# A change to a kernel

A Trainium2 kernel in Tile for eight cores. Each change is traced through the code before it is run; then its result is given, and at the end why.

## The inputs

From the reference program:

~~~python
kernel_name = 'mk_flamingo_gated_d1_seqx_r8_f744bf'
~~~

The reference program's inputs, by name, type and shape, before any split over the cores:

~~~text
x: bfloat16 [32, 128, 128]
ctx_1024: bfloat16 [32, 128, 128]
g_xattn: bfloat16 [1]
g_ffn: bfloat16 [1]
L0_xattn_W_q: bfloat16 [16, 128, 8]
L0_xattn_W_k: bfloat16 [16, 128, 8]
L0_xattn_W_v: bfloat16 [16, 128, 8]
L0_xattn_W_o: bfloat16 [128, 128]
L0_xattn_b_o: bfloat16 [128]
L0_ffn_W1: bfloat16 [512, 128]
L0_ffn_b1: bfloat16 [512]
L0_ffn_W2: bfloat16 [128, 512]
L0_ffn_b2: bfloat16 [128]
~~~

## The kernel

This version passes the check below.

~~~python
import concourse.bass as bass
import concourse.tile as tile
from concourse import mybir
from concourse.libnrt import get_dma_mask_from_physical, logical_to_physical_core_id
BF16 = mybir.dt.bfloat16
F32 = mybir.dt.float32
ACT = mybir.ActivationFunctionType
ALU = mybir.AluOpType
AX = mybir.AxisListType
NB = 4
S = 128
D = 128
H = 16
DK = 8
EPS = 1e-5
SCALE = 1.0 / 8.0**0.5
def input_shard_spec():
    eight = ("core_a", "core_b", "hbm")
    return {"x": (eight, None, None), "ctx_1024": (eight, None, None)}
def kernel(tc: tile.TileContext, ins: dict, outs: list) -> None:
    nc = tc.nc
    x, ctx = ins["x"], ins["ctx_1024"]
    out = outs[0]
    Pool = mybir.EngineType.Pool
    SP = mybir.EngineType.SP
    PE, DVE, ACTE = mybir.EngineType.PE, mybir.EngineType.DVE, mybir.EngineType.Activation
    with (
        tc.sbuf_pool(name="const", bufs=1) as const,
        tc.sbuf_pool(name="work", bufs=2) as work,
        tc.psum_pool(name="ps_s", bufs=2) as ps_s,
        tc.psum_pool(name="ps_m", bufs=2) as ps_m,
        tc.psum_pool(name="ps_1", bufs=1) as ps_1,
        tc.manual_schedule(engines={PE, DVE, ACTE, Pool}),
    ):
        def bank(shape, dt, name):
            return ps_m.tile(shape, dt, name=name, tag="m")
        xr = const.tile([S, NB, D], BF16, name="xr")
        cr = const.tile([128, 4, D], BF16, name="cr")
        wn3 = [const.tile([16, D * DK], BF16, name=f"w{n}") for n in "qkv"]
        w3 = [ins[f"L0_xattn_W_{n}"].rearrange("h d k -> h (d k)") for n in "qkv"]
        gt = const.tile([128, 2], BF16, name="gt")
        w1n = const.tile([128, 4, D], BF16, name="w1n")
        w2n = const.tile([128, 512], BF16, name="w2n")
        won = const.tile([128, 128], BF16, name="won")
        bo = const.tile([1, 128], BF16, name="bo")
        b1 = const.tile([4, 128], BF16, name="b1")
        b2 = const.tile([1, 128], BF16, name="b2")
        nc.gpsimd.dma_start(out=cr[:], in_=ctx.rearrange("b (q i) d -> (b q) i d", i=4))
        nc.sync.dma_start(out=xr[:, 0, :], in_=x[0])
        nc.sync.dma_start(out=wn3[0][:], in_=w3[0])
        nc.sync.dma_start(out=wn3[1][:], in_=w3[1])
        nc.sync.dma_start(out=xr[:, 1:NB, :], in_=x[1:NB].rearrange("b s d -> s b d"))
        nc.sync.dma_start(out=wn3[2][:], in_=w3[2])
        nc.sync.dma_start(out=w1n[:], in_=ins["L0_ffn_W1"].rearrange("(c p) d -> p c d", p=128))
        nc.sync.dma_start(out=w2n[:], in_=ins["L0_ffn_W2"][:, :])
        nc.sync.dma_start(out=won[:], in_=ins["L0_xattn_W_o"][:, :])
        nc.sync.dma_start(out=gt[:, 0:1], in_=ins["g_xattn"][:].partition_broadcast(128))
        nc.sync.dma_start(out=gt[:, 1:2], in_=ins["g_ffn"][:].partition_broadcast(128))
        nc.sync.dma_start(out=bo[:], in_=ins["L0_xattn_b_o"][:].unsqueeze(0))
        nc.sync.dma_start(out=b1[:], in_=ins["L0_ffn_b1"][:].rearrange("(c p) -> c p", c=4))
        nc.sync.dma_start(out=b2[:], in_=ins["L0_ffn_b2"][:].unsqueeze(0))
        ones = const.tile([128, 128], BF16, name="ones")
        nc.vector.memset(ones[:], 1.0)
        warm = const.tile([128, 1], F32, name="warm")
        nc.vector.memset(warm[:], 0.0)
        nc.scalar.activation(warm[:], warm[:], ACT.Exp)
        nhalf = const.tile([128, NB], F32, name="nhalf")
        nc.vector.memset(nhalf[:], -0.5)
        onesf = const.tile([128, 128], F32, name="onesf")
        nc.vector.memset(onesf[:], 1.0)
        ident = const.tile([128, 128], BF16, name="ident")
        nc.gpsimd.affine_select(
            out=ident[:], in_=ones[:], compare_op=ALU.is_equal, fill=0.0,
            base=0, pattern=[[-1, 128]], channel_multiplier=1,
        )
        mk = const.tile([128, 4, 4], BF16, name="mk")
        nc.gpsimd.affine_select(
            out=mk[:], in_=ones[:, 0:16].rearrange("p (j g) -> p j g", j=4), compare_op=ALU.is_ge, fill=0.0,
            base=0, pattern=[[-8, 4], [-32, 4]], channel_multiplier=1,
        )
        nc.gpsimd.affine_select(
            out=mk[:], in_=mk[:], compare_op=ALU.is_ge, fill=0.0,
            base=7, pattern=[[8, 4], [32, 4]], channel_multiplier=-1,
        )
        mf = const.tile([128, 4], F32, name="mf")
        m4 = const.tile([128, 4, S], BF16, name="m4")
        sel4 = const.tile([4, 4, 128], BF16, name="sel4")
        vau = const.tile([128, NB, H, DK + 1], BF16, name="vau")
        spare = ps_s.tile([128, 2, 512], F32, name="spare", tag="s")
        def spin(n):
            for _ in range(n):
                nc.tensor.matmul(spare[:, 0, 0:128], ones[:], ones[:], start=True, stop=True)
        st1 = const.tile([128, NB, 6], F32, name="st1")
        mv1 = const.tile([128, NB, 2], F32, name="mv1")
        rs1 = const.tile([128, NB], F32, name="rs1")
        xn = const.tile([128, NB, D], BF16, name="xn")
        qbd = [const.tile([128, 4, S], BF16, name=f"qbd{b}") for b in range(NB)]
        def bn(st, src, b):
            nc.vector.bn_stats(st[:, b, :], src[:, b, :])
        def aggr(st, mv, b):
            nc.vector.bn_aggr(mv[:, b, :], st[:, b, :])
        def eps(mv, lo, hi):
            nc.vector.tensor_scalar(out=mv[:, lo:hi, 1], in0=mv[:, lo:hi, 1], scalar1=EPS, scalar2=None, op0=ALU.add)
        def rstd(rs, mv, lo, hi):
            nc.gpsimd.tensor_tensor(out=rs[:, lo:hi], in0=mv[:, lo:hi, 1], in1=nhalf[:, lo:hi], op=ALU.pow)
        def ln_apply(dst, src, b, mv, rs, eng=None):
            (eng or nc.vector).tensor_scalar(
                out=dst, in0=src, scalar1=mv[:, b, 0:1], scalar2=rs[:, b : b + 1],
                op0=ALU.subtract, op1=ALU.mult,
            )
        def tr(src, name):
            p = bank([128, 128], BF16, name)
            nc.tensor.transpose(p[:], src, ident[:])
            return p
        xnT = [const.tile([128, S], BF16, name=f"xnT{b}") for b in range(NB)]
        qs = {}
        def q_apply(b, eng=None):
            ln_apply(xn[:, b, :], xr[:, b, :], b, mv1, rs1, eng)
        def q_tr(b):
            qs[b] = tr(xn[:, b, :], "pxt")
        def q_copy(b):
            nc.vector.tensor_copy(xnT[b][:], qs[b][:])
        def q_mm(b):
            qs[b] = bank([128, S], F32, "pq")
            nc.tensor.matmul(qs[b][:], wt[0], xnT[b][:], start=True, stop=True)
        def q_mask(b, lo=0, hi=4):
            nc.vector.tensor_tensor(
                out=qbd[b][:, lo:hi], in0=qs[b][:].unsqueeze(1).to_broadcast([128, hi - lo, S]), in1=m4[:, lo:hi],
                op=ALU.mult,
            )
        wt3 = const.tile([128, 3, H, DK], BF16, name="wt3")
        wt = [wt3[:, i].rearrange("d h k -> d (h k)") for i in range(3)]
        def w_t(i, p):
            v = wn3[i][:].rearrange("w (d k) -> w k d", k=DK)
            for k in range(DK):
                nc.tensor.transpose(p[:, k, :], v[:, k, :], ident[0:16, 0:16])
        def w_copy(i, p):
            nc.scalar.copy(wt3[:, i], p[:].rearrange("d k h -> d h k"))
        def chunk_mask():
            nc.vector.tensor_copy(m4[:], mf[:].unsqueeze(2).to_broadcast([128, 4, S]))
        pT = const.tile([128, NB, H, S], BF16, name="pT")
        x1 = const.tile([128, NB, D], F32, name="x1")
        rec = const.tile([128, NB, H], F32, name="rec")
        units = {}
        def scores(u, cuts=1):
            b, gg = divmod(u, 2)
            ps = ps_s.tile([128, 2, 4, S], F32, name="ps", tag="s")
            units[u] = ps
            step = 4 // cuts
            for c in range(cuts):
                for i in range(2):
                    g = 2 * gg + i
                    js = slice(c * step, c * step + step)
                    nc.tensor.matmul(
                        ps[:, i, js], kT[32 * g : 32 * g + 32, b, :], qbd[b][32 * g : 32 * g + 32, js, :],
                        start=True, stop=True,
                    )
        def expu(u):
            b, gg = divmod(u, 2)
            nc.scalar.activation(
                pT[:, b, 8 * gg : 8 * gg + 8, :], units.pop(u)[:].rearrange("t i j s -> t (i j) s"), ACT.Exp, scale=SCALE
            )
        def pv_unit(u):
            b, gg = divmod(u, 2)
            for h in range(8 * gg, 8 * gg + 8):
                nc.tensor.matmul(po[:, b % 2, h, :], pT[:, b, h, :], vau[:, b, h, :], start=True, stop=True)
        os_ = [const.tile([128, H, DK], BF16, name=f"o{b}") for b in range(NB)]
        def norm(b, lo=0, hi=H):
            hs = slice(lo, hi)
            nc.vector.reciprocal(rec[:, b, hs], po[:, b % 2, hs, DK])
            nc.vector.tensor_tensor(
                out=os_[b][:, hs], in0=po[:, b % 2, hs, 0:DK],
                in1=rec[:, b, hs].unsqueeze(2).to_broadcast([128, hi - lo, DK]), op=ALU.mult,
            )
        oT = [const.tile([128, 128], BF16, name=f"oT{b}") for b in range(NB)]
        ot = {}
        def o_base(b):
            nc.tensor.matmul(x1p[:, b, :], ident[:], xr[:, b, :], start=True, stop=False)
            nc.tensor.matmul(x1p[:, b, :], ones[0:1, :], bog[:], start=False, stop=False)
        def o_tr(b):
            ot[b] = tr(os_[b][:].rearrange("s h k -> s (h k)"), "pot")
        def o_copy(b):
            nc.vector.tensor_copy(oT[b][:], ot[b][:])
        def o_mm(b):
            nc.tensor.matmul(x1p[:, b, :], oT[b][:], woT[:], start=False, stop=True)
        st2 = const.tile([128, NB, 6], F32, name="st2")
        mv2 = const.tile([128, NB, 2], F32, name="mv2")
        rs2 = const.tile([128, NB], F32, name="rs2")
        mine = [const.tile([128, D], BF16, name=f"mine{b}") for b in range(NB)]
        xT2 = [const.tile([128, S], BF16, name=f"xT2{b}") for b in range(NB)]
        hid = {}
        xn2 = [const.tile([128, D], BF16, name=f"xn2{b}") for b in range(NB)]
        f1t = {}
        def l_apply(b):
            ln_apply(xn2[b][:], x1p[:, b, :], b, mv2, rs2)
        def l_tr(b):
            f1t[b] = tr(xn2[b][:], "pxt2")
        def l_copy(b):
            nc.vector.tensor_copy(xT2[b][:], f1t[b][:])
        def keep(b):
            nc.scalar.copy(x1[:, b, :], x1p[:, b, :])
        def f1(b):
            ph = ps_s.tile([128, 4, S], F32, name="ph", tag="s")
            nc.tensor.matmul(ph[:], b1[:], sel4[:], start=True, stop=False)
            for c in range(4):
                nc.tensor.matmul(ph[:, c, :], w1T[:, c, :], xT2[b][:], start=False, stop=c == 3)
            hid[b] = ph
        def gelu(b):
            hT = work.tile([128, 4, S], BF16, name="hT")
            nc.scalar.activation(hT[:], hid[b][:], ACT.Gelu)
            hid[b] = hT
        def f2(b):
            pf = bank([128, D], F32, "pf")
            nc.tensor.matmul(pf[:], ones[0:1, :], b2[:], start=True, stop=False)
            for c in range(4):
                nc.tensor.matmul(pf[:], hid[b][:, c, :], w2T[:, c, :], start=False, stop=c == 3)
            hid[b] = pf
        def fin(b):
            nc.vector.scalar_tensor_tensor(
                out=mine[b][:], in0=hid[b][:], scalar=tg[:, 1:2], in1=x1[:, b, :], op0=ALU.mult, op1=ALU.add
            )
        wn = [w1n[:].rearrange("p c d -> p (c d)"), w2n[:]]
        rsum = const.tile([128, 2], F32, name="rsum")
        th = const.tile([128, 2], F32, name="th")
        nth = const.tile([128, 2], F32, name="nth")
        wT = [const.tile([128, 4, 128], BF16, name=f"wT{i}") for i in range(2)]
        w1T, w2T = wT
        pos = [const.tile([128, 512], BF16, name=f"pos{i}") for i in range(2)]
        neg = [const.tile([128, 512], BF16, name=f"neg{i}") for i in range(2)]
        nident = const.tile([128, 128], BF16, name="nident")
        def w_sum(i):
            nc.vector.tensor_reduce(rsum[:, i : i + 1], wn[i], AX.X, ALU.add, apply_absolute_value=True)
        def w_thr_mm(i):
            qs["t"] = bank([128, 1], F32, "pth")
            nc.tensor.matmul(qs["t"][:], onesf[:], rsum[:, i : i + 1], start=True, stop=True)
        def w_thr(i):
            c = slice(i, i + 1)
            nc.vector.tensor_scalar(
                out=th[:, c], in0=qs["t"][:], scalar1=0.5 / 65536.0, scalar2=0.5e-8, op0=ALU.mult, op1=ALU.max
            )
            nc.vector.tensor_scalar(out=nth[:, c], in0=th[:, c], scalar1=-1.0, scalar2=None, op0=ALU.mult)
        def w_pos(i, eng, lo=0, hi=512):
            eng.tensor_scalar(out=pos[i][:, lo:hi], in0=wn[i][:, lo:hi], scalar1=th[:, i : i + 1], scalar2=None, op0=ALU.is_gt)
        def w_neg(i, eng, lo=0, hi=512):
            eng.tensor_scalar(out=neg[i][:, lo:hi], in0=wn[i][:, lo:hi], scalar1=nth[:, i : i + 1], scalar2=None, op0=ALU.is_lt)
        def w_tr(i):
            for c in range(4):
                cs = slice(c * 128, c * 128 + 128)
                nc.tensor.matmul(pwt[:, i, c, :], pos[i][:, cs], ident[:], start=True, stop=False)
                nc.tensor.matmul(pwt[:, i, c, :], neg[i][:, cs], nident[:], start=False, stop=True)
        def w_out(i):
            nc.scalar.copy(wT[i][:], pwt[:, i])
        tg = const.tile([128, 2], F32, name="tg")
        woT = const.tile([128, 128], BF16, name="woT")
        bog = const.tile([1, 128], BF16, name="bog")
        def wo_tr():
            qs["o"] = tr(won[:], "pwo")
        def wo_prep():
            nc.vector.tensor_scalar(out=woT[:], in0=qs["o"][:], scalar1=tg[:, 0:1], scalar2=None, op0=ALU.mult)
            nc.vector.tensor_scalar(out=bog[:], in0=bo[:], scalar1=tg[0:1, 0:1], scalar2=None, op0=ALU.mult)
        V, G = nc.vector, nc.gpsimd
        nc.gpsimd.memset(vau[:, :, :, DK : DK + 1], 1.0)
        spin(15)
        bn(st1, xr, 0)
        aggr(st1, mv1, 0)
        eps(mv1, 0, 1)
        rstd(rs1, mv1, 0, 1)
        nc.vector.tensor_reduce(mf[:], mk[:], AX.X, ALU.add)
        chunk_mask()
        pwq = ps_1.tile([128, DK, 16], BF16, name="pwq", tag="po")
        w_t(0, pwq)
        w_copy(0, pwq)
        pc = ps_1.tile([128, 4, 128], BF16, name="pct", tag="x1")
        for i in range(4):
            nc.tensor.transpose(pc[:, i, :], cr[:, i, :], ident[:])
        cxT = const.tile([128, NB, 4, 32], BF16, name="cxT")
        nc.scalar.copy(cxT[:], pc[:].rearrange("d i (b q) -> d b i q", q=32))
        cxf = cxT[:].rearrange("d b i q -> d (b i q)")
        pwk = bank([128, DK, 16], BF16, "pwk")
        w_t(1, pwk)
        w_copy(1, pwk)
        q_apply(0)
        bn(st1, xr, 1)
        q_tr(0)
        aggr(st1, mv1, 1)
        q_copy(0)
        eps(mv1, 1, 2)
        rstd(rs1, mv1, 1, 2)
        bn(st1, xr, 2)
        q_mm(0)
        kT = const.tile([128, NB, S], BF16, name="kT")
        pk = ps_s.tile([128, NB, S], F32, name="pk", tag="s")
        nc.tensor.matmul(pk[:, 0], wt[1], cxf[:, 0:S], start=True, stop=True)
        nc.scalar.copy(kT[:, 0], pk[:, 0])
        q_mask(0, 0, 2)
        for j in (2, 3):
            nc.scalar.mul(qbd[0][:, j, :], qs[0][:], mf[:, j : j + 1])
        nc.tensor.matmul(pk[:, 1:NB], wt[1], cxf[:, S:], start=True, stop=True)
        pwv = bank([128, DK, 16], BF16, "pwv")
        w_t(2, pwv)
        scores(0, 2)
        w_copy(2, pwv)
        bn(st1, xr, 3)
        q_apply(1)
        q_tr(1)
        aggr(st1, mv1, 2)
        aggr(st1, mv1, 3)
        eps(mv1, 2, 4)
        rstd(rs1, mv1, 2, 4)
        q_apply(2, G)
        q_apply(3, G)
        nc.gpsimd.tensor_scalar(out=nident[:], in0=ident[:], scalar1=-1.0, scalar2=None, op0=ALU.mult)
        nc.gpsimd.affine_select(
            out=sel4[:], in_=ones[0:4, :].unsqueeze(1).to_broadcast([4, 4, 128]), compare_op=ALU.is_equal, fill=0.0,
            base=0, pattern=[[-1, 4], [0, 128]], channel_multiplier=1,
        )
        expu(0)
        nc.vector.tensor_copy(kT[:, 1:NB], pk[:, 1:NB])
        q_copy(1)
        pv = bank([128, NB, H, DK], F32, "pv")
        for b in range(NB):
            nc.tensor.matmul(pv[:, b].rearrange("t h k -> t (h k)"), cxf[:, S * b : S * b + S], wt[2], start=True, stop=True)
        q_mm(1)
        scores(1)
        nc.scalar.activation(tg[:], gt[:], ACT.Tanh)
        expu(1)
        q_mask(1)
        q_tr(2)
        q_copy(2)
        nc.vector.tensor_copy(vau[:, :, :, 0:DK], pv[:])
        po = ps_1.tile([128, 2, H, DK + 1], F32, name="po", tag="po")
        x1p = ps_1.tile([128, NB, D], F32, name="x1p", tag="x1")
        scores(2)
        expu(2)
        q_mm(2)
        pv_unit(0)
        q_mask(2)
        q_tr(3)
        q_copy(3)
        q_mm(3)
        scores(3)
        expu(3)
        pv_unit(1)
        w_sum(1)
        norm(0)
        o_tr(0)
        w_thr_mm(1)
        q_mask(3)
        o_copy(0)
        w_thr(1)
        w_pos(1, G, 0, 256)
        w_pos(1, G, 256, 512)
        wo_tr()
        wo_prep()
        scores(4)
        expu(4)
        pv_unit(2)
        o_base(0)
        o_mm(0)
        bn(st2, x1p, 0)
        aggr(st2, mv2, 0)
        eps(mv2, 0, 1)
        rstd(rs2, mv2, 0, 1)
        w_neg(1, G, 0, 256)
        scores(5)
        expu(5)
        pv_unit(3)
        w_sum(0)
        norm(1)
        o_tr(1)
        o_base(1)
        w_thr_mm(0)
        l_apply(0)
        o_copy(1)
        w_thr(0)
        o_mm(1)
        l_tr(0)
        w_neg(1, G, 256, 512)
        scores(6)
        expu(6)
        pv_unit(4)
        w_pos(0, V)
        w_neg(0, V)
        l_copy(0)
        bn(st2, x1p, 1)
        aggr(st2, mv2, 1)
        eps(mv2, 1, 2)
        rstd(rs2, mv2, 1, 2)
        scores(7)
        expu(7)
        pv_unit(5)
        norm(2)
        o_tr(2)
        o_base(2)
        l_apply(1)
        o_copy(2)
        o_mm(2)
        l_tr(1)
        l_copy(1)
        bn(st2, x1p, 2)
        aggr(st2, mv2, 2)
        eps(mv2, 2, 3)
        rstd(rs2, mv2, 2, 3)
        pwt = ps_s.tile([128, 2, 4, 128], F32, name="pwt", tag="s")
        w_tr(0)
        w_tr(1)
        pv_unit(6)
        norm(3, 0, 8)
        w_out(0)
        pv_unit(7)
        w_out(1)
        norm(3, 8, 16)
        o_tr(3)
        f1(0)
        o_base(3)
        o_copy(3)
        o_mm(3)
        l_apply(2)
        l_tr(2)
        bn(st2, x1p, 3)
        aggr(st2, mv2, 3)
        eps(mv2, 3, 4)
        rstd(rs2, mv2, 3, 4)
        l_copy(2)
        f1(1)
        gelu(0)
        keep(0)
        gelu(1)
        f2(0)
        keep(1)
        keep(2)
        fin(0)
        l_apply(3)
        l_tr(3)
        l_copy(3)
        f1(2)
        gelu(2)
        keep(3)
        f1(3)
        gelu(3)
        f2(1)
        fin(1)
        f2(2)
        fin(2)
        f2(3)
        fin(3)
        gat = [nc.dram_tensor(f"gat{b}", [8, S, D], BF16) for b in range(NB)]
        ov = out.rearrange("(r b) s d -> b r (s d)", b=NB)
        with tc.collective(
            replica_groups=[list(range(8))], shared_outs=[e[:] for e in gat], sems=NB
        ) as cc:
            for arm in tc.SwitchCoreId([Pool, SP], n=128):
                phys = int(arm) % 128
                rank = arm.logical % 8
                base = arm.logical - rank
                p_of = [logical_to_physical_core_id(base + r, arm.node_id_4) for r in range(8)]
                if rank == 0:
                    cc.wait_entry_barrier(synchronizes=[gat[NB - 1][:]])
                    for b in range(NB):
                        nc.sync.dma_start(out=out[b], in_=mine[b][:])
                        cc.wait_inc(
                            cc.sems[b],
                            sum(get_dma_mask_from_physical(p_of[r], phys).bit_count() for r in range(1, 8)),
                            acquire=[gat[b][:]],
                        )
                        nc.sync.dma_start(out=ov[b, 1:8], in_=gat[b][1:8].rearrange("r s d -> r (s d)"))
                else:
                    for b in range(NB):
                        cc.remote_dma(
                            gat[b][rank], mine[b][:], remote_sem=cc.sems[b],
                            pid=p_of[0] % 8, routing_id=arm.pa.rid,
                            dma_engine_mask=get_dma_mask_from_physical(phys, p_of[0]),
                        )
~~~

## The check

Each version is built for the chip and then run in the instruction-level simulator with its race detector on. The run must end, and the outputs must be finite and agree with the reference within bounds. A version can fail by a data race, a semaphore race, a deadlock, NaN or inf, wrong values, a read of memory that it has not written, or a refusal by the build. The simulator fills memory that was never written with NaN and refuses most reads of bytes that still belong to an earlier tile. Tile gives a tile its slot at its first write; tiles of one tag take their slots in the order in which the code first writes them, while other ready work may be reordered; a deadlock over slots is found when the kernel is built. The race detector takes semaphore waits and drains, with what follows from them, as order. Queue order serves between TensorE's matmuls and transposes, except in the row-tile case below; on another engine it does not order a compute instruction's write after an earlier compute instruction's read, whatever the distance. It also counts as data races, when nothing orders them, two engines on one PSUM bank and 32-partition quadrant, reads included; two matmuls from different row tiles of one tiling mode into one bank and quadrant; and two Pool instructions in which different Q7 cores both read or both write the same 16 partitions, the cores being counted from each operand's start partition. A wait on an engine's compute instruction covers its earlier compute instructions. Most reads of SBUF or PSUM bytes last written under another tensor's name are refused, padding included.

## Change 1, to the kernel above

~~~diff
--- before.py
+++ after.py
@@ -14,6 +14,20 @@
 DK = 8
 EPS = 1e-5
 SCALE = 1.0 / 8.0**0.5
+ORDER = """
+    mf m4 nident bn0 wqtr sel4 aggr0 eps0 ctr rstd0 wktr ccopy bn1 qapply0 wvtr wkcopy bn3 wqcopy
+    bn2 qtr0 aggr3 kmm0 aggr1 kmm1 aggr2 qcopy0 kcopy0 eps2 eps1 wvcopy kcopy1 rstd1 qmm0 vmm tanh
+    qmaskA0 rstd2 qapply1 scores0 qmaskB0 qapply2 vcopy exp0 qtr1 scores1 qcopy1 qapply3 wsum0 qtr2
+    qmm1 exp1 pv0 qmaskA1 qmaskB1 scores2 qcopy2 pv1 wsum1 exp2 qmm2 qtr3 scores3 qmaskB2 qcopy3
+    exp3 qmaskA2 wthrmm1 qmm3 recip0 scores4 qmaskA3 pv2 norm0 exp4 scores5 wthr1 qmaskB3 otr0
+    w2posa pv3 ocopy0 wthrmm0 bog exp5 recip1 obase0 wthr0 wotr scores6 w2negb norm1 pv4 w1pos exp6
+    otr1 woprep scores7 ocopy1 pv5 w1neg w2posb omm0 obase1 omm1 recip2 exp7 obase2 lbn0 wtr0 norm2
+    w2nega laggr0 pv6 lbn1 leps0 keep1 otr2 laggr1 keep0 pv7 recip3a wout0 leps1 ocopy2 lrstd0
+    norm3a wtr1 recip3b norm3 omm2 lrstd1 obase3 lapply0 wout1 otr3 lbn2 ltr0 ocopy3 table laggr2
+    lapply1 omm3 leps2 lbn3 ltr1 fb0 lrstd2 lcopy0 laggr3 f10 leps3 lcopy1 fb1 lapply2 lrstd3 gelu0
+    f11 ltr2 lapply3 gelu1 fb2 lcopy2 ltr3 keep2 f12 keep3 lcopy3 fb3 gelu2 f13 f21 gelu3 f22 fin1
+    fin2 f23 f20 fin3 fin0
+"""
 def input_shard_spec():
     eight = ("core_a", "core_b", "hbm")
     return {"x": (eight, None, None), "ctx_1024": (eight, None, None)}
@@ -43,8 +57,8 @@
         w2n = const.tile([128, 512], BF16, name="w2n")
         won = const.tile([128, 128], BF16, name="won")
         bo = const.tile([1, 128], BF16, name="bo")
-        b1 = const.tile([4, 128], BF16, name="b1")
-        b2 = const.tile([1, 128], BF16, name="b2")
+        bias = const.tile([128, 3, 128], BF16, name="bias")
+        nc.vector.memset(bias[:], 0.0)
         nc.gpsimd.dma_start(out=cr[:], in_=ctx.rearrange("b (q i) d -> (b q) i d", i=4))
         nc.sync.dma_start(out=xr[:, 0, :], in_=x[0])
         nc.sync.dma_start(out=wn3[0][:], in_=w3[0])
@@ -57,8 +71,8 @@
         nc.sync.dma_start(out=gt[:, 0:1], in_=ins["g_xattn"][:].partition_broadcast(128))
         nc.sync.dma_start(out=gt[:, 1:2], in_=ins["g_ffn"][:].partition_broadcast(128))
         nc.sync.dma_start(out=bo[:], in_=ins["L0_xattn_b_o"][:].unsqueeze(0))
-        nc.sync.dma_start(out=b1[:], in_=ins["L0_ffn_b1"][:].rearrange("(c p) -> c p", c=4))
-        nc.sync.dma_start(out=b2[:], in_=ins["L0_ffn_b2"][:].unsqueeze(0))
+        nc.sync.dma_start(out=bias[0:4, 0, :], in_=ins["L0_ffn_b1"][:].rearrange("(c p) -> c p", c=4))
+        nc.sync.dma_start(out=bias[0:1, 1, :], in_=ins["L0_ffn_b2"][:].unsqueeze(0))
         ones = const.tile([128, 128], BF16, name="ones")
         nc.vector.memset(ones[:], 1.0)
         warm = const.tile([128, 1], F32, name="warm")
@@ -84,7 +98,7 @@
         )
         mf = const.tile([128, 4], F32, name="mf")
         m4 = const.tile([128, 4, S], BF16, name="m4")
-        sel4 = const.tile([4, 4, 128], BF16, name="sel4")
+        sel4 = const.tile([128, 4, 128], BF16, name="sel4")
         vau = const.tile([128, NB, H, DK + 1], BF16, name="vau")
         spare = ps_s.tile([128, 2, 512], F32, name="spare", tag="s")
         def spin(n):
@@ -130,53 +144,46 @@
             )
         wt3 = const.tile([128, 3, H, DK], BF16, name="wt3")
         wt = [wt3[:, i].rearrange("d h k -> d (h k)") for i in range(3)]
-        def w_t(i, p):
-            v = wn3[i][:].rearrange("w (d k) -> w k d", k=DK)
-            for k in range(DK):
-                nc.tensor.transpose(p[:, k, :], v[:, k, :], ident[0:16, 0:16])
-        def w_copy(i, p):
-            nc.scalar.copy(wt3[:, i], p[:].rearrange("d k h -> d h k"))
         def chunk_mask():
             nc.vector.tensor_copy(m4[:], mf[:].unsqueeze(2).to_broadcast([128, 4, S]))
         pT = const.tile([128, NB, H, S], BF16, name="pT")
         x1 = const.tile([128, NB, D], F32, name="x1")
         rec = const.tile([128, NB, H], F32, name="rec")
         units = {}
-        def scores(u, cuts=1):
-            b, gg = divmod(u, 2)
-            ps = ps_s.tile([128, 2, 4, S], F32, name="ps", tag="s")
+        def scores(u):
+            b, jj = divmod(u, 2)
+            js = slice(2 * jj, 2 * jj + 2)
+            ps = ps_s.tile([128, 4, 2, S], F32, name="ps", tag="s")
             units[u] = ps
-            step = 4 // cuts
-            for c in range(cuts):
-                for i in range(2):
-                    g = 2 * gg + i
-                    js = slice(c * step, c * step + step)
-                    nc.tensor.matmul(
-                        ps[:, i, js], kT[32 * g : 32 * g + 32, b, :], qbd[b][32 * g : 32 * g + 32, js, :],
-                        start=True, stop=True,
-                    )
+            for g in range(4):
+                nc.tensor.matmul(
+                    ps[:, g], kT[32 * g : 32 * g + 32, b, :], qbd[b][32 * g : 32 * g + 32, js, :], start=True, stop=True
+                )
         def expu(u):
-            b, gg = divmod(u, 2)
-            nc.scalar.activation(
-                pT[:, b, 8 * gg : 8 * gg + 8, :], units.pop(u)[:].rearrange("t i j s -> t (i j) s"), ACT.Exp, scale=SCALE
-            )
+            b, jj = divmod(u, 2)
+            nc.scalar.activation(heads(pT, b, jj), units.pop(u)[:], ACT.Exp, scale=SCALE)
+        def heads(t, b, jj):
+            return t[:, b].rearrange("p (g j) s -> p g j s", j=4)[:, :, 2 * jj : 2 * jj + 2, :]
         def pv_unit(u):
-            b, gg = divmod(u, 2)
-            for h in range(8 * gg, 8 * gg + 8):
-                nc.tensor.matmul(po[:, b % 2, h, :], pT[:, b, h, :], vau[:, b, h, :], start=True, stop=True)
+            b, jj = divmod(u, 2)
+            for g in range(4):
+                for h in (4 * g + 2 * jj, 4 * g + 2 * jj + 1):
+                    nc.tensor.matmul(po[:, b % 2, h, :], pT[:, b, h, :], vau[:, b, h, :], start=True, stop=True)
         os_ = [const.tile([128, H, DK], BF16, name=f"o{b}") for b in range(NB)]
-        def norm(b, lo=0, hi=H):
-            hs = slice(lo, hi)
-            nc.vector.reciprocal(rec[:, b, hs], po[:, b % 2, hs, DK])
+        rv = rec[:].rearrange("p b (g j) -> p b g j", j=4)
+        ov_ = [o[:].rearrange("p (g j) k -> p g j k", j=4) for o in os_]
+        def recip(b, lo=0, hi=4):
+            nc.vector.reciprocal(rv[:, b, :, lo:hi], pov[b % 2][:, :, lo:hi, DK])
+        def norm(b, lo=0, hi=4):
             nc.vector.tensor_tensor(
-                out=os_[b][:, hs], in0=po[:, b % 2, hs, 0:DK],
-                in1=rec[:, b, hs].unsqueeze(2).to_broadcast([128, hi - lo, DK]), op=ALU.mult,
+                out=ov_[b][:, :, lo:hi, :], in0=pov[b % 2][:, :, lo:hi, 0:DK],
+                in1=rv[:, b, :, lo:hi].unsqueeze(3).to_broadcast([128, 4, hi - lo, DK]), op=ALU.mult,
             )
         oT = [const.tile([128, 128], BF16, name=f"oT{b}") for b in range(NB)]
         ot = {}
         def o_base(b):
             nc.tensor.matmul(x1p[:, b, :], ident[:], xr[:, b, :], start=True, stop=False)
-            nc.tensor.matmul(x1p[:, b, :], ones[0:1, :], bog[:], start=False, stop=False)
+            nc.tensor.matmul(x1p[:, b, :], ones[:], bias[:, 2, :], start=False, stop=False)
         def o_tr(b):
             ot[b] = tr(os_[b][:].rearrange("s h k -> s (h k)"), "pot")
         def o_copy(b):
@@ -199,19 +206,19 @@
             nc.vector.tensor_copy(xT2[b][:], f1t[b][:])
         def keep(b):
             nc.scalar.copy(x1[:, b, :], x1p[:, b, :])
+        def fb(b):
+            hid[b] = ps_s.tile([128, 4, S], F32, name="ph", tag="s")
+            nc.tensor.matmul(hid[b][:], bias[:, 0, :], sel4[:], start=True, stop=False)
         def f1(b):
-            ph = ps_s.tile([128, 4, S], F32, name="ph", tag="s")
-            nc.tensor.matmul(ph[:], b1[:], sel4[:], start=True, stop=False)
             for c in range(4):
-                nc.tensor.matmul(ph[:, c, :], w1T[:, c, :], xT2[b][:], start=False, stop=c == 3)
-            hid[b] = ph
+                nc.tensor.matmul(hid[b][:, c, :], w1T[:, c, :], xT2[b][:], start=False, stop=c == 3)
         def gelu(b):
-            hT = work.tile([128, 4, S], BF16, name="hT")
+            hT = const.tile([128, 4, S], BF16, name=f"hT{b}")
             nc.scalar.activation(hT[:], hid[b][:], ACT.Gelu)
             hid[b] = hT
         def f2(b):
             pf = bank([128, D], F32, "pf")
-            nc.tensor.matmul(pf[:], ones[0:1, :], b2[:], start=True, stop=False)
+            nc.tensor.matmul(pf[:], ones[:], bias[:, 1, :], start=True, stop=False)
             for c in range(4):
                 nc.tensor.matmul(pf[:], hid[b][:, c, :], w2T[:, c, :], start=False, stop=c == 3)
             hid[b] = pf
@@ -243,207 +250,121 @@
             eng.tensor_scalar(out=pos[i][:, lo:hi], in0=wn[i][:, lo:hi], scalar1=th[:, i : i + 1], scalar2=None, op0=ALU.is_gt)
         def w_neg(i, eng, lo=0, hi=512):
             eng.tensor_scalar(out=neg[i][:, lo:hi], in0=wn[i][:, lo:hi], scalar1=nth[:, i : i + 1], scalar2=None, op0=ALU.is_lt)
-        def w_tr(i):
-            for c in range(4):
-                cs = slice(c * 128, c * 128 + 128)
-                nc.tensor.matmul(pwt[:, i, c, :], pos[i][:, cs], ident[:], start=True, stop=False)
-                nc.tensor.matmul(pwt[:, i, c, :], neg[i][:, cs], nident[:], start=False, stop=True)
-        def w_out(i):
-            nc.scalar.copy(wT[i][:], pwt[:, i])
         tg = const.tile([128, 2], F32, name="tg")
         woT = const.tile([128, 128], BF16, name="woT")
-        bog = const.tile([1, 128], BF16, name="bog")
         def wo_tr():
             qs["o"] = tr(won[:], "pwo")
         def wo_prep():
             nc.vector.tensor_scalar(out=woT[:], in0=qs["o"][:], scalar1=tg[:, 0:1], scalar2=None, op0=ALU.mult)
-            nc.vector.tensor_scalar(out=bog[:], in0=bo[:], scalar1=tg[0:1, 0:1], scalar2=None, op0=ALU.mult)
+        def bog():
+            nc.vector.tensor_scalar(out=bias[0:1, 2, :], in0=bo[:], scalar1=tg[0:1, 0:1], scalar2=None, op0=ALU.mult)
         V, G = nc.vector, nc.gpsimd
+        cxT = const.tile([128, NB, 4, 32], BF16, name="cxT")
+        cxf = cxT[:].rearrange("d b i q -> d (b i q)")
+        kT = const.tile([128, NB, S], BF16, name="kT")
+        po = ps_1.tile([128, 2, H, DK + 1], F32, name="po", tag="po")
+        pov = [po[:, i].rearrange("p (g j) k -> p g j k", j=4) for i in range(2)]
+        x1p = ps_1.tile([128, NB, D], F32, name="x1p", tag="x1")
+        hold = {}
+        def wtr(i):
+            if i == 0:
+                hold[i] = po[:].rearrange("p a h k -> p (a h k)")[:, 0:64].bitcast(BF16).rearrange("p (k h) -> p k h", h=16)
+            elif i == 1:
+                hold[i] = po[:].rearrange("p a h k -> p (a h k)")[:, 64:128].bitcast(BF16).rearrange("p (k h) -> p k h", h=16)
+            else:
+                hold[i] = bank([128, DK, 16], BF16, "pwv")[:]
+            v = wn3[i][:].rearrange("w (d k) -> w k d", k=DK)
+            for k in range(DK):
+                nc.tensor.transpose(hold[i][:, k, :], v[:, k, :], ident[0:16, 0:16])
+        def wcopy(i):
+            nc.scalar.copy(wt3[:, i], hold.pop(i).rearrange("d k h -> d h k"))
+        def ctr():
+            hold["c"] = x1p[:].rearrange("p b d -> p (b d)")[:, 0:256].bitcast(BF16).rearrange("p (i c) -> p i c", i=4)
+            for i in range(4):
+                nc.tensor.transpose(hold["c"][:, i, :], cr[:, i, :], ident[:])
+        def ccopy():
+            nc.scalar.copy(cxT[:], hold.pop("c").rearrange("d i (b q) -> d b i q", q=32))
+        def kmm(part):
+            if part == 0:
+                hold["k"] = ps_s.tile([128, NB, S], F32, name="pk", tag="s")
+                nc.tensor.matmul(hold["k"][:, 0], wt[1], cxf[:, 0:S], start=True, stop=True)
+            else:
+                nc.tensor.matmul(hold["k"][:, 1:NB], wt[1], cxf[:, S:], start=True, stop=True)
+        def kcopy(part):
+            if part == 0:
+                nc.scalar.copy(kT[:, 0], hold["k"][:, 0])
+            else:
+                nc.vector.tensor_copy(kT[:, 1:NB], hold["k"][:, 1:NB])
+        def vmm():
+            hold["v"] = bank([128, NB, H, DK], F32, "pv")
+            for b in range(NB):
+                nc.tensor.matmul(
+                    hold["v"][:, b].rearrange("t h k -> t (h k)"), cxf[:, S * b : S * b + S], wt[2], start=True, stop=True
+                )
+        def vcopy():
+            nc.vector.tensor_copy(vau[:, :, :, 0:DK], hold["v"][:])
+        def do_sel4():
+            nc.gpsimd.affine_select(
+                out=sel4[:], in_=ones[:].unsqueeze(1).to_broadcast([128, 4, 128]), compare_op=ALU.is_equal, fill=0.0,
+                base=0, pattern=[[-1, 4], [0, 128]], channel_multiplier=1,
+            )
+        def w_back(i):
+            if "w" not in hold:
+                hold["w"] = ps_s.tile([128, 2, 4, 128], F32, name="pwt", tag="s")
+            for c in range(4):
+                cs = slice(c * 128, c * 128 + 128)
+                nc.tensor.matmul(hold["w"][:, i, c, :], pos[i][:, cs], ident[:], start=True, stop=False)
+                nc.tensor.matmul(hold["w"][:, i, c, :], neg[i][:, cs], nident[:], start=False, stop=True)
+        steps = {
+            "mf": lambda: nc.vector.tensor_reduce(mf[:], mk[:], AX.X, ALU.add),
+            "m4": chunk_mask,
+            "ctr": ctr, "ccopy": ccopy, "vmm": vmm, "vcopy": vcopy, "sel4": do_sel4, "bog": bog,
+            "nident": lambda: nc.gpsimd.tensor_scalar(out=nident[:], in0=ident[:], scalar1=-1.0, scalar2=None, op0=ALU.mult),
+            "tanh": lambda: nc.scalar.activation(tg[:], gt[:], ACT.Tanh),
+            "wotr": wo_tr, "woprep": wo_prep,
+            "w1pos": lambda: w_pos(0, V), "w1neg": lambda: w_neg(0, V),
+            "w2posa": lambda: w_pos(1, G, 0, 256), "w2posb": lambda: w_pos(1, G, 256, 512),
+            "w2nega": lambda: w_neg(1, G, 0, 256), "w2negb": lambda: w_neg(1, G, 256, 512),
+            "recip3a": lambda: recip(3, 0, 2), "norm3a": lambda: norm(3, 0, 2),
+            "recip3b": lambda: recip(3, 2, 4),
+            "table": lambda: None,
+        }
+        for i, n in enumerate("qkv"):
+            steps[f"w{n}tr"] = lambda i=i: wtr(i)
+            steps[f"w{n}copy"] = lambda i=i: wcopy(i)
+        for i in range(2):
+            steps |= {
+                f"kmm{i}": lambda i=i: kmm(i), f"kcopy{i}": lambda i=i: kcopy(i),
+                f"wsum{i}": lambda i=i: w_sum(i), f"wthrmm{i}": lambda i=i: w_thr_mm(i), f"wthr{i}": lambda i=i: w_thr(i),
+                f"wtr{i}": lambda i=i: w_back(i),
+                f"wout{i}": lambda i=i: nc.scalar.copy(wT[i][:], hold["w"][:, i]),
+            }
+        for lo, hi in ((0, 1), (1, 2), (2, 4)):
+            steps[f"eps{lo}"] = lambda lo=lo, hi=hi: eps(mv1, lo, hi)
+            steps[f"rstd{lo}"] = lambda lo=lo, hi=hi: rstd(rs1, mv1, lo, hi)
+        for b in range(NB):
+            steps |= {
+                f"bn{b}": lambda b=b: bn(st1, xr, b), f"aggr{b}": lambda b=b: aggr(st1, mv1, b),
+                f"qapply{b}": lambda b=b: q_apply(b, V if b < 2 else G),
+                f"qtr{b}": lambda b=b: q_tr(b), f"qcopy{b}": lambda b=b: q_copy(b), f"qmm{b}": lambda b=b: q_mm(b),
+                f"qmaskA{b}": lambda b=b: q_mask(b, 0, 2), f"qmaskB{b}": lambda b=b: q_mask(b, 2, 4),
+                f"recip{b}": lambda b=b: recip(b), f"norm{b}": lambda b=b: norm(b, 2 if b == 3 else 0, 4),
+                f"otr{b}": lambda b=b: o_tr(b), f"ocopy{b}": lambda b=b: o_copy(b),
+                f"obase{b}": lambda b=b: o_base(b), f"omm{b}": lambda b=b: o_mm(b),
+                f"lbn{b}": lambda b=b: bn(st2, x1p, b), f"laggr{b}": lambda b=b: aggr(st2, mv2, b),
+                f"leps{b}": lambda b=b: eps(mv2, b, b + 1), f"lrstd{b}": lambda b=b: rstd(rs2, mv2, b, b + 1),
+                f"lapply{b}": lambda b=b: l_apply(b), f"ltr{b}": lambda b=b: l_tr(b), f"lcopy{b}": lambda b=b: l_copy(b),
+                f"keep{b}": lambda b=b: keep(b), f"fb{b}": lambda b=b: fb(b), f"f1{b}": lambda b=b: f1(b),
+                f"gelu{b}": lambda b=b: gelu(b), f"f2{b}": lambda b=b: f2(b), f"fin{b}": lambda b=b: fin(b),
+            }
+        for u in range(2 * NB):
+            steps |= {
+                f"scores{u}": lambda u=u: scores(u), f"exp{u}": lambda u=u: expu(u), f"pv{u}": lambda u=u: pv_unit(u),
+            }
         nc.gpsimd.memset(vau[:, :, :, DK : DK + 1], 1.0)
         spin(15)
-        bn(st1, xr, 0)
-        aggr(st1, mv1, 0)
-        eps(mv1, 0, 1)
-        rstd(rs1, mv1, 0, 1)
-        nc.vector.tensor_reduce(mf[:], mk[:], AX.X, ALU.add)
-        chunk_mask()
-        pwq = ps_1.tile([128, DK, 16], BF16, name="pwq", tag="po")
-        w_t(0, pwq)
-        w_copy(0, pwq)
-        pc = ps_1.tile([128, 4, 128], BF16, name="pct", tag="x1")
-        for i in range(4):
-            nc.tensor.transpose(pc[:, i, :], cr[:, i, :], ident[:])
-        cxT = const.tile([128, NB, 4, 32], BF16, name="cxT")
-        nc.scalar.copy(cxT[:], pc[:].rearrange("d i (b q) -> d b i q", q=32))
-        cxf = cxT[:].rearrange("d b i q -> d (b i q)")
-        pwk = bank([128, DK, 16], BF16, "pwk")
-        w_t(1, pwk)
-        w_copy(1, pwk)
-        q_apply(0)
-        bn(st1, xr, 1)
-        q_tr(0)
-        aggr(st1, mv1, 1)
-        q_copy(0)
-        eps(mv1, 1, 2)
-        rstd(rs1, mv1, 1, 2)
-        bn(st1, xr, 2)
-        q_mm(0)
-        kT = const.tile([128, NB, S], BF16, name="kT")
-        pk = ps_s.tile([128, NB, S], F32, name="pk", tag="s")
-        nc.tensor.matmul(pk[:, 0], wt[1], cxf[:, 0:S], start=True, stop=True)
-        nc.scalar.copy(kT[:, 0], pk[:, 0])
-        q_mask(0, 0, 2)
-        for j in (2, 3):
-            nc.scalar.mul(qbd[0][:, j, :], qs[0][:], mf[:, j : j + 1])
-        nc.tensor.matmul(pk[:, 1:NB], wt[1], cxf[:, S:], start=True, stop=True)
-        pwv = bank([128, DK, 16], BF16, "pwv")
-        w_t(2, pwv)
-        scores(0, 2)
-        w_copy(2, pwv)
-        bn(st1, xr, 3)
-        q_apply(1)
-        q_tr(1)
-        aggr(st1, mv1, 2)
-        aggr(st1, mv1, 3)
-        eps(mv1, 2, 4)
-        rstd(rs1, mv1, 2, 4)
-        q_apply(2, G)
-        q_apply(3, G)
-        nc.gpsimd.tensor_scalar(out=nident[:], in0=ident[:], scalar1=-1.0, scalar2=None, op0=ALU.mult)
-        nc.gpsimd.affine_select(
-            out=sel4[:], in_=ones[0:4, :].unsqueeze(1).to_broadcast([4, 4, 128]), compare_op=ALU.is_equal, fill=0.0,
-            base=0, pattern=[[-1, 4], [0, 128]], channel_multiplier=1,
-        )
-        expu(0)
-        nc.vector.tensor_copy(kT[:, 1:NB], pk[:, 1:NB])
-        q_copy(1)
-        pv = bank([128, NB, H, DK], F32, "pv")
-        for b in range(NB):
-            nc.tensor.matmul(pv[:, b].rearrange("t h k -> t (h k)"), cxf[:, S * b : S * b + S], wt[2], start=True, stop=True)
-        q_mm(1)
-        scores(1)
-        nc.scalar.activation(tg[:], gt[:], ACT.Tanh)
-        expu(1)
-        q_mask(1)
-        q_tr(2)
-        q_copy(2)
-        nc.vector.tensor_copy(vau[:, :, :, 0:DK], pv[:])
-        po = ps_1.tile([128, 2, H, DK + 1], F32, name="po", tag="po")
-        x1p = ps_1.tile([128, NB, D], F32, name="x1p", tag="x1")
-        scores(2)
-        expu(2)
-        q_mm(2)
-        pv_unit(0)
-        q_mask(2)
-        q_tr(3)
-        q_copy(3)
-        q_mm(3)
-        scores(3)
-        expu(3)
-        pv_unit(1)
-        w_sum(1)
-        norm(0)
-        o_tr(0)
-        w_thr_mm(1)
-        q_mask(3)
-        o_copy(0)
-        w_thr(1)
-        w_pos(1, G, 0, 256)
-        w_pos(1, G, 256, 512)
-        wo_tr()
-        wo_prep()
-        scores(4)
-        expu(4)
-        pv_unit(2)
-        o_base(0)
-        o_mm(0)
-        bn(st2, x1p, 0)
-        aggr(st2, mv2, 0)
-        eps(mv2, 0, 1)
-        rstd(rs2, mv2, 0, 1)
-        w_neg(1, G, 0, 256)
-        scores(5)
-        expu(5)
-        pv_unit(3)
-        w_sum(0)
-        norm(1)
-        o_tr(1)
-        o_base(1)
-        w_thr_mm(0)
-        l_apply(0)
-        o_copy(1)
-        w_thr(0)
-        o_mm(1)
-        l_tr(0)
-        w_neg(1, G, 256, 512)
-        scores(6)
-        expu(6)
-        pv_unit(4)
-        w_pos(0, V)
-        w_neg(0, V)
-        l_copy(0)
-        bn(st2, x1p, 1)
-        aggr(st2, mv2, 1)
-        eps(mv2, 1, 2)
-        rstd(rs2, mv2, 1, 2)
-        scores(7)
-        expu(7)
-        pv_unit(5)
-        norm(2)
-        o_tr(2)
-        o_base(2)
-        l_apply(1)
-        o_copy(2)
-        o_mm(2)
-        l_tr(1)
-        l_copy(1)
-        bn(st2, x1p, 2)
-        aggr(st2, mv2, 2)
-        eps(mv2, 2, 3)
-        rstd(rs2, mv2, 2, 3)
-        pwt = ps_s.tile([128, 2, 4, 128], F32, name="pwt", tag="s")
-        w_tr(0)
-        w_tr(1)
-        pv_unit(6)
-        norm(3, 0, 8)
-        w_out(0)
-        pv_unit(7)
-        w_out(1)
-        norm(3, 8, 16)
-        o_tr(3)
-        f1(0)
-        o_base(3)
-        o_copy(3)
-        o_mm(3)
-        l_apply(2)
-        l_tr(2)
-        bn(st2, x1p, 3)
-        aggr(st2, mv2, 3)
-        eps(mv2, 3, 4)
-        rstd(rs2, mv2, 3, 4)
-        l_copy(2)
-        f1(1)
-        gelu(0)
-        keep(0)
-        gelu(1)
-        f2(0)
-        keep(1)
-        keep(2)
-        fin(0)
-        l_apply(3)
-        l_tr(3)
-        l_copy(3)
-        f1(2)
-        gelu(2)
-        keep(3)
-        f1(3)
-        gelu(3)
-        f2(1)
-        fin(1)
-        f2(2)
-        fin(2)
-        f2(3)
-        fin(3)
+        for name in ORDER.split():
+            steps[name]()
         gat = [nc.dram_tensor(f"gat{b}", [8, S, D], BF16) for b in range(NB)]
         ov = out.rearrange("(r b) s d -> b r (s d)", b=NB)
         with tc.collective(
~~~

### Trace

1. Hunks in order.
- ORDER: a string of step names that replaces the straight-line body.
- `b1`, `b2` become slots 0 and 1 of `bias` [128,3,128], zeroed by VectorE and then partly loaded by DMA; `bog` becomes slot 2. `sel4` grows to 128 partitions.
- `scores`, `expu`, `pv_unit`: a unit now holds four head groups g and two j, in a tile [128,4,2,S] of tag "s". It was two g and four j.
- `norm` splits into `recip` and `norm` over strided views of `po`.
- `f1` splits into `fb` and `f1`; `hT` becomes four const tiles.
- `wqtr`, `wktr` and `ctr` use bitcast views of `po` and `x1p`; `pwv` stays in tag "m".
- A `steps` dictionary holds lambdas, and the loop calls them.

2. Names and bindings. Does a lambda capture a late loop value? The printed ones bind `i=i`, `b=b`, `u=u`, `lo=lo`. Names such as `fb0`, `f10`, `recip3a`, `norm3` and `table` all have keys. `norm3` covers j 2:4 and `norm3a` covers 0:2. Every name resolves.

3. `bias`. `nc.vector.memset(bias[:], 0.0)` precedes `dma_start(out=bias[0:4, 0, :]...)`, the load of row 0 of slot 1, and `bog` in row 0 of slot 2. With `ones[:]` as stationary operand the 127 zero rows add nothing. For `fb`, the stationary rows 4..127 are zero, and `sel4` is written on all 128 partitions by `affine_select` with a 128-partition input. In ORDER `bog` stands before `obase0`, and `tanh` before `bog`. Values hold, and all bytes are written first.

4. Bitcast views. `po` is 2·16·9·4 = 1152 bytes per partition; columns 0:64 and 64:128 as BF16 give 128 elements each, which is 8·16. `x1p[..0:256]` gives 512 BF16 elements, which is 4·128. These are the same tile names that `pv0` and `obase0` later overwrite with `start=True`, after `wqcopy`, `wkcopy` and `ccopy` in ORDER. `pv` reads only elements that its own matmuls wrote. Closed.

5. Tag "m", two slots. First writes in order: pwv, qtr0, qmm0, pv, qtr1, qtr2, qmm1, qmm2, qtr3, wthrmm1, qmm3, otr0, wthrmm0, wotr, otr1, otr2, otr3, ltr0..3, f21, f22, f23, f20. Each needs a slot to be free, so of the tiles before it at most one may still be unconsumed.
- qmm0 needs `qcopy0`, which stands before it.
- qtr1 needs qmaskA0 and qmaskB0, both before it.
- qtr2 needs vcopy: before it. qmm2 needs qcopy2: before it.
- otr0 needs wthr1, and wthrmm0 needs qmaskB3; both precede.
- ltr1 needs ocopy3: `ocopy3` stands before `ltr1`.
- f23 needs fin1, and f20 needs fin2; both precede.
No slot cycle.

6. Tag "s", two slots of 4096 bytes: spare, pk, scores0..7, pwt, fb0..3. scores1 needs kcopy0 and kcopy1; both precede. scores5 needs exp3, and scores7 needs exp5; both precede. wtr0 follows exp6; fb0 follows exp7. fb1 needs wout0 and wout1; both precede. fb2 needs gelu0 and fb3 needs gelu1; both precede. No deadlock here. PSUM: four banks for "s", two for "m", two for "po" and "x1", which is eight.

7. Dependencies of the values. scores0 (b=0, js 0:2) needs only qmaskA0, and it stands before scores0; scores1 needs qmaskB0, also before. scores7 (b=3, js 2:4) needs qmaskB3, before. pv4 rewrites `po[:, 0]` after norm0; pv6 rewrites `po[:, 1]` after norm1. Head order: `heads` selects 4g+2jj and 4g+2jj+1, the same heads that `pv_unit` visits. Consistent.

8. Accumulation bits. Groups in the `x1p` bank run obase0, omm0, obase1, omm1, obase2, omm2, obase3, omm3. Does any `start=True` open inside another group? No; each omm closes before the next obase. `fb` starts a whole bank and each `f1` column then adds. `w_back` finishes pos plus neg per c, with i in its own bank. No partial sum is lost.

9. Banks in `scores`. The new lines are `ps = ps_s.tile([128, 4, 2, S], F32...)` and `nc.tensor.matmul(ps[:, g], kT[32 * g : 32 * g + 32, b, :], qbd[b][32 * g : 32 * g + 32, js, :]...)`. Per partition, `ps[:, g]` is 2·128·4 = 1024 bytes. So g=0 covers bytes 0..1023, g=1 covers 1024..2047, g=2 covers 2048..3071 and g=3 covers 3072..4095. With 2048-byte banks, g=0 and g=1 share the first bank, and g=2 and g=3 share the second.
The contraction runs over 32 partitions starting at 32g, so g=0 sits in row tile 0 and g=1 in row tile 32, in one 32-row tiling mode. Both write partitions 0..127, so all four quadrants coincide.

10. Could anything order g=0 and g=1? They are consecutive TensorE instructions with no wait written between them. The Trainium skill, on its PSUM page, says that different row tiles may not access one PSUM bank at the same time, that software must synchronise them, and that disjoint columns do not help. Its TensorE page adds that matmuls in distinct row groups run concurrently. Tile gives two TensorE instructions queue order only, which does not serve across row tiles. The operands `kT` and `qbd[b]` come from earlier steps; a wait for them precedes g=0 and puts no completion of g=0 before g=1.

11. Was the old layout the same? There `ps[:, i, js]` with four j gave each i 2048 bytes, a full bank, and g = 2·gg + i. So one row tile wrote each bank within a unit, and `cuts=2` only split one row tile's columns. The next unit on the same slot had an `expu` read between. The old layout kept row tiles in separate banks; the new one does not.

12. Middle and last trips. scores4 and scores7 repeat the same pairs in whichever slot they get, so the fault recurs in all eight units. It does not depend on timing or slot, since both slots are two whole banks.

13. Remaining places. `recip` and `norm` read `po` through three free dims with one PSUM tensor input on VectorE; `rec` is in SBUF, so the one-PSUM-input rule holds. `expu` reads and writes three free dims on ScalarE. `hT` adds two tiles of 1024 bytes each, which is small. The collective is unchanged, and all four `fin` steps precede it.

14. Weighing. No build refusal or slot cycle appears in the order. The certain fault is the pair g=0, g=1 of scores0: two row tiles writing one bank and quadrant with nothing between them. It is met in the first attention unit, before any output. The forecast is a data race, on the PSUM-bank clause.

Verdict before the run: it fails with a data race (chance of passing: 4 in 100).

### Result

The version failed with a data race.

~~~text
concourse.bass_interp.WorkerRaceCondition: Worker process crashed during simulation: 1 (exit code 1), 2 (exit code 1), 3 (exit code 1), 4 (exit code 1), 5 (exit code 1), 6 (exit code 1), 7 (exit code 1), 8 (exit code 1)
Worker 1 raised bass_rust.PsumBankConflict: PSUM bank conflict (core 0): PE WRITE(ps_297) and the earlier PE WRITE(ps_297) both use PSUM bank 0, partitions 0-31, and nothing orders them: the earlier instruction is PE instruction #104 and engine PE is only synchronized with PE instructions through #94. PSUM collision: two Tensor Engine matmuls from different row tiles (stationary operands at SBUF partitions 0 and 32, tiling mode 32x128) write the same PSUM bank quadrant (partitions 0-127 and 0-127) without ordering. The PE array runs different row tiles of one tiling mode concurrently; on trn2  [cut]
Prior Instruction I-298 :  PE Matmult wait:S[DVE_88]>=22 out=[dt.float32@ps_297_set:[[1024, 128], [1, 256]]] in=[dt.bfloat16@qbd0_160_set:[[512, 32], [1, 256]], dt.bfloat16@kT_208_set:[[512, 32], [1, 128]]] start_tensor_calc=True stop_tensor_calc=True tile_size=(32, 128) tile_position=(0, 0) ldweights=False  layer=timed_kernel
Current Instruction I-299 :  PE Matmult out=[dt.float32@ps_297_set+256:[[1024, 128], [1, 256]]] in=[dt.bfloat16@qbd0_160_set+16384:[[512, 32], [1, 256]], dt.bfloat16@kT_208_set+16384:[[512, 32], [1, 128]]] start_tensor_calc=True stop_tensor_calc=True tile_size=(32, 128) tile_position=(32, 0) ldweights=False  layer=timed_kernel
Prior Instruction Traceback:
File "kernel.py", line 367, in kernel
steps[name]()
File "kernel.py", line 362, in <lambda>
f"scores{u}": lambda u=u: scores(u), f"exp{u}": lambda u=u: expu(u), f"pv{u}": lambda u=u: pv_unit(u),
File "kernel.py", line 159, in scores
nc.tensor.matmul(
Current In
~~~

## Trying a fix

Step 9 found this fault. In the message, I-298 and I-299 are its g=0 and g=1, at tile positions (0, 0) and (32, 0), offsets 0 and 256 of ps_297 in bank 0. A repair needs one row tile per bank per unit; scores0 must then follow qmaskB0.

~~~diff
--- before.py
+++ after.py
@@ -18,5 +18,5 @@
     mf m4 nident bn0 wqtr sel4 aggr0 eps0 ctr rstd0 wktr ccopy bn1 qapply0 wvtr wkcopy bn3 wqcopy
     bn2 qtr0 aggr3 kmm0 aggr1 kmm1 aggr2 qcopy0 kcopy0 eps2 eps1 wvcopy kcopy1 rstd1 qmm0 vmm tanh
-    qmaskA0 rstd2 qapply1 scores0 qmaskB0 qapply2 vcopy exp0 qtr1 scores1 qcopy1 qapply3 wsum0 qtr2
+    qmaskA0 rstd2 qapply1 qmaskB0 scores0 qapply2 vcopy exp0 qtr1 scores1 qcopy1 qapply3 wsum0 qtr2
     qmm1 exp1 pv0 qmaskA1 qmaskB1 scores2 qcopy2 pv1 wsum1 exp2 qmm2 qtr3 scores3 qmaskB2 qcopy3
     exp3 qmaskA2 wthrmm1 qmm3 recip0 scores4 qmaskA3 pv2 norm0 exp4 scores5 wthr1 qmaskB3 otr0
@@ -152,22 +152,21 @@
         units = {}
         def scores(u):
-            b, jj = divmod(u, 2)
-            js = slice(2 * jj, 2 * jj + 2)
-            ps = ps_s.tile([128, 4, 2, S], F32, name="ps", tag="s")
+            b, gg = divmod(u, 2)
+            ps = ps_s.tile([128, 2, 4, S], F32, name="ps", tag="s")
             units[u] = ps
-            for g in range(4):
+            for i in range(2):
+                g = 2 * gg + i
                 nc.tensor.matmul(
-                    ps[:, g], kT[32 * g : 32 * g + 32, b, :], qbd[b][32 * g : 32 * g + 32, js, :], start=True, stop=True
+                    ps[:, i], kT[32 * g : 32 * g + 32, b, :], qbd[b][32 * g : 32 * g + 32, :, :], start=True, stop=True
                 )
         def expu(u):
-            b, jj = divmod(u, 2)
-            nc.scalar.activation(heads(pT, b, jj), units.pop(u)[:], ACT.Exp, scale=SCALE)
-        def heads(t, b, jj):
-            return t[:, b].rearrange("p (g j) s -> p g j s", j=4)[:, :, 2 * jj : 2 * jj + 2, :]
+            b, gg = divmod(u, 2)
+            nc.scalar.activation(
+                pT[:, b, 8 * gg : 8 * gg + 8, :], units.pop(u)[:].rearrange("t i j s -> t (i j) s"), ACT.Exp, scale=SCALE
+            )
         def pv_unit(u):
-            b, jj = divmod(u, 2)
-            for g in range(4):
-                for h in (4 * g + 2 * jj, 4 * g + 2 * jj + 1):
-                    nc.tensor.matmul(po[:, b % 2, h, :], pT[:, b, h, :], vau[:, b, h, :], start=True, stop=True)
+            b, gg = divmod(u, 2)
+            for h in range(8 * gg, 8 * gg + 8):
+                nc.tensor.matmul(po[:, b % 2, h, :], pT[:, b, h, :], vau[:, b, h, :], start=True, stop=True)
         os_ = [const.tile([128, H, DK], BF16, name=f"o{b}") for b in range(NB)]
         rv = rec[:].rearrange("p b (g j) -> p b g j", j=4)
~~~

Each ps[:, i] is 4·128·4 = 2048 bytes, one bank for one row tile, and slot reuse waits for the exp step. The unit now reads all four j, so qmaskB0 moves ahead of scores0; the other batches' masks already precede. recip3a and norm3a stand after pv7, so their j split still reads finished heads. Tile counts are unchanged. The remaining risk is a hidden fault in the bitcast views or the reordered tail. Chance of passing: 82 in 100.

The patched version passed the check.

The pass confirms that the regrouped units, with `qmaskB0` ahead of `scores0`, satisfy the detector and the reference; the patched version was not run on a chip. The patch cures the fault. It gives up the two-j units, and `scores0` before `qmaskB0`. "A repair needs one row tile per bank per unit" is too strict: completion waits between the two row tiles' writes would also serve.

## Why change 1 failed

The Trainium skill's PSUM page gives the rule: two row tiles of one tiling mode may not write one bank and quadrant at the same time, software has to synchronise them, and disjoint columns do not help. In the original kernel `ps[:, i]` was a whole bank with one row tile in each unit, and the exp step's read stood before the slot's next scores.

A chip would be harmed: the same page measured error 1004 for such writes at four or more fp32 columns, and here there are 256 (not run).

The trace in hindsight. Steps 9 and 10 decided it, and step 11 named the layout that the patched version restores.

Step 4 is false in "`pv` reads only elements that its own matmuls wrote": the pv steps read `pT` and `vau`, and it is `recip` and `norm` that read what those matmuls wrote in `po`.

Step 7 is false in "needs only `qmaskA0`": scores0 also reads `kT[:, 0]`, written by `kcopy0`, which precedes it.

Step 13 is false in "`recip` and `norm` read `po` through three free dims": `recip` fixes `DK` and so has two, g and j; `norm` has three.

None of these changes the finding. The failing run stopped before the g=2 and g=3 pair and the later units. The patched version passed with every unit regrouped, and no second fault showed.

To carry over. When a change regroups matmuls that contract over slices of the 128 partitions, recompute the bytes of each output and check that no two row tiles of one tiling mode write one PSUM bank and quadrant unless the later write waits for the earlier one to complete.
